# A change to a kernel

A Trainium2 kernel in raw Bass. Each change is traced through the code before it is run; then its result is given, and at the end why.

## The inputs

From the reference program:

~~~python
kernel_name = 'mk_seq_preln_d2_jaxref_r8_4d83df'
~~~

The reference program's inputs, by name, type and shape:

~~~text
L0_attn_x: float32 [4, 1024, 128]
L0_attn_W: float32 [128, 256]
L0_ffn_Wr: float32 [128, 8]
L0_ffn_br: float32 [8]
L0_ffn_ln_g: float32 [128]
L0_ffn_ln_b: float32 [128]
L0_ffn_W1: float32 [8, 128, 512]
L0_ffn_b1: float32 [8, 512]
L0_ffn_W2: float32 [8, 512, 128]
L0_ffn_b2: float32 [8, 128]
L1_attn_wq: float32 [128, 128]
L1_attn_wk: float32 [128, 128]
L1_attn_wv: float32 [128, 128]
L1_attn_wo: float32 [128, 128]
L1_ffn_router_w: float32 [128, 16]
L1_ffn_router_b: float32 [16]
L1_ffn_w1: float32 [16, 128, 256]
L1_ffn_b1: float32 [16, 256]
L1_ffn_w2: float32 [16, 256, 128]
L1_ffn_b2: float32 [16, 128]
~~~

## The kernel

This version passes the check below. Parts that the changes do not touch are left out, as marked.

~~~python
from contextlib import ExitStack
import concourse.bass as bass
from concourse import mybir
ALU = mybir.AluOpType
ACT = mybir.ActivationFunctionType
F32 = mybir.dt.float32
F16 = mybir.dt.float16
BF16 = mybir.dt.bfloat16
U32 = mybir.dt.uint32
AX_X = mybir.AxisListType.X
ds = bass.ds
P = 128
EPS = 1e-5
WS = 8.0
PBIAS = 6.931471805599453
def build(nc, L0_attn_x, L0_attn_W, L0_ffn_Wr, L0_ffn_br, L0_ffn_ln_g, L0_ffn_ln_b, L0_ffn_W1, L0_ffn_b1,
          L0_ffn_W2, L0_ffn_b2, L1_attn_wq, L1_attn_wk, L1_attn_wv, L1_attn_wo, L1_ffn_router_w,
          L1_ffn_router_b, L1_ffn_w1, L1_ffn_b1, L1_ffn_w2, L1_ffn_b2, out):
    B, S, D = L0_attn_x.shape
    NT = B * S // P
    TB = 4
    N = TB * P
    NB = NT // TB
    JT = S // P
    E0, _, F0 = L0_ffn_W1.shape
    E1, _, F1 = L1_ffn_w1.shape
    SCORE = 1.0 / float((D / 16) ** 0.5)
    assert D == P and NB == 2 * B and JT == 2 * TB and E0 * F0 == E1 * F1 and E0 == JT
    G = 2
    GT = NT // G
    GB = GT // TB
# ... lines 32 to 38 left out
    STEPS = NB * E1
# ... lines 40 to 42 left out
    with ExitStack() as ctx:
        def sb(name, shape, dt=F32):
            return ctx.enter_context(nc.sbuf_tensor(name, shape, dt))
        def sem(name):
            return ctx.enter_context(nc.semaphore(name))
        ps = ctx.enter_context(nc.psum_tensor("ps", [P, 8, N], F32))
        x = sb("x", [P, NT, D])
# ... lines 50 to 55 stand in the diff
        W_raw = sb("W_raw", [P, 2 * D])
        W_hi = sb("W_hi", [P, 2 * D], F16)
        W_lo = sb("W_lo", [P, 2 * D], F16)
        Wr = [sb("Wr0", [P, E0]), sb("Wr1", [P, E1])]
        br = [sb("br0", [P, E0]), sb("br1", [P, E1])]
        b1 = sb("b1", [P, E1, F1 // P])
        b2 = sb("b2", [E1, D])
# ... lines 63 to 69 left out
        w1_hi = sb("w1_hi", [P, EF], F16)
        w1_lo = sb("w1_lo", [P, EF], F16)
        w2_parts = sb("w2_parts", [P, W2_AT + EF // P, 2, P], F16)
# ... lines 73 to 76 left out
        pw_hi = sb("pw_hi", [P, 4, D], F16)
        pw_lo = sb("pw_lo", [P, 4, D], F16)
# ... lines 79 to 120 left out
        b1_rows = sb("b1_rows", [P, F0], F16)
        b2_rows = sb("b2_rows", [P, D], F16)
        qk_room = sb("qk_room", [P, 4 * S], F16)
        xs_t = sb("xs_t", [P, 2, TB, P])
        s_hi = sb("s_hi", [P, TB, NI0, P], F16)
        s_lo = sb("s_lo", [P, TB, NI0, P], F16)
        ysb = sb("ysb", [P, 2, N])
        xT32 = sb("xT32", [P, 2, N])
        wA = sb("wA", [P, 2, N])
        wB = sb("wB", [P, 2, N])
        wC = sb("wC", [P, 2, N])
        wD = sb("wD", [P, 2, N])
        hT = sb("hT", [P, 2, N])
        top = sb("top", [P, GT, 8])
        idx = sb("idx", [P, GT, 8], U32)
        idf = sb("idf", [P, GT, 8])
        den = sb("den", [P, GT])
        rden = sb("rden", [P, GT])
# ... lines 139 to 144 stand in the diff
        h32 = sb("h32", [P, 4, N])
        h_parts = sb("h_parts", [P, 2, QS, NI1, N], F16)
        h_hi, h_lo = h_parts[:, 0], h_parts[:, 1]
        qk = qk_room
        q_hi, q_lo, k_hi, k_lo = (qk[:, n * S:(n + 1) * S] for n in range(4))
        VC = D + 2
        v_hi = sb("v_hi", [P, JT, VC], F16)
        v_lo = sb("v_lo", [P, JT, VC], F16)
# ... lines 153 to 156 left out
        o_parts = ysb[:].rearrange("p a n -> p (a n)").bitcast(F16).rearrange("p (a j n) -> p a j n", a=2, j=JT)
# ... lines 158 to 165 left out
        xg = wA
        prob32 = [wA[:, 0, :], wA[:, 1, :], wB[:, 0, :], wB[:, 1, :]]
        xg_hi, xg_lo = (wB[:].rearrange("p a n -> p (a n)").bitcast(F16).rearrange("p (a q n) -> p a q n", a=2, q=2)[:, k]
                        for k in range(2))
        selq = wC[:, 0, :].bitcast(F16).rearrange("p (q n) -> p q n", q=2)
# ... lines 171 to 175 left out
        pr_hi = stage_b[:].bitcast(F16).rearrange("p (a k n) -> p a k n", a=2, k=JT)
# ... lines 177 to 224 left out
        pool_const = sem("pool_const")
        pool_zero = sem("pool_zero")
        consts = sem("consts")
        W_split = sem("W_split")
        W_hi_done = sem("W_hi_done")
# ... lines 230 to 250 left out
        c_ready = sem("c_ready")
# ... lines 252 to 271 left out
        qk_lo = sem("qk_lo")
# ... lines 273 to 277 left out
        p_exp = sem("p_exp")
# ... lines 279 to 288 left out
        o_hi_done = sem("o_hi_done")
        o_lo_done = sem("o_lo_done")
        wo_mm = sem("wo_mm")
        x3_done = sem("x3_done")
        x_in = L0_attn_x.rearrange("b (j p) d -> b p j d", p=P)
        x2_nat = x2_dram.rearrange("b (j p) d -> b p j d", p=P)
# ... lines 295 to 305 stand in the diff
            if not (isinstance(count, int) and count <= 0):
                engine.wait_ge(semaphore, count)
        PAIRS = QUADS // 2
        assert 2 * (PAIRS - 2) * N == EF
        @block.sync
        def _(sp):
            for b in range(B):
                sp.dma_start(x[:, JT * b:JT * (b + 1), :], x_in[b]).then_inc(in_x[b], 16)
                if b == 0:
                    sp.dma_start(W_raw[:], L0_attn_W).then_inc(in_W, 16)
# ... lines 316 to 337 left out
            for q in range(QUADS + 2):
                if q < QUADS:
# ... lines 340 to 344 left out
                    sp.dma_start(xs_t[:, q % 2], xs_dram[g][k * N:(k + 1) * N, :].rearrange("(t p) d -> p t d", p=P)).then_inc(in_xs[q % 2], 16)
                if q == 1:
                    sp.wait_ge(ew_lo, E0)
                    sp.dma_start(stage_a[:].rearrange("p (e f) -> p e f", e=E1), L1_ffn_w1.rearrange("e d f -> d e f")).then_inc(in_w1, 16)
                    sp.dma_start(stage_b[:].rearrange("p (e f) -> p e f", e=E1),
                                 L1_ffn_w2.rearrange("e (p c) d -> p e (c d)", p=P)).then_inc(in_w2, 16)
                if q >= 2:
                    g, k = (q - 2) // QG, (q - 2) % QG
                    sp.wait_ge(y_cp, 2 * (q - 1))
                    sp.dma_start(ys_dram[g][k * N:(k + 1) * N, :].rearrange("(t p) d -> p t d", p=P),
# ... lines 355 to 362 left out
            for i in range(NB):
                sp.wait_ge(acc_done, (i + 1) * E1)
                sp.dma_start(out_per[i // 2][:, (i % 2) * N:(i % 2 + 1) * N],
# ... lines 366 to 368 left out
        def _(pool):
            I32 = mybir.dt.int32
            nc.gpsimd.memset(ident[:], 0.0).then_inc(pool_zero, 1)
# ... lines 372 to 374 left out
            nc.gpsimd.iota(iota_i[:], [[1, E1]], channel_multiplier=0).then_inc(pool_zero, 1)
# ... lines 376 to 378 left out
            nc.gpsimd.memset(half[:], 0.5).then_inc(pool_const, 1)
            nc.gpsimd.memset(eps_c[:], EPS).then_inc(pool_const, 1)
            nc.gpsimd.memset(pbias_c[:], PBIAS).then_inc(pool_const, 1)
            nc.gpsimd.memset(ones_bf[:], 1.0).then_inc(pool_const, 1)
            nc.gpsimd.memset(ones8[:], 1.0).then_inc(pool_const, 1)
            pool.wait_ge(pool_zero, 7)
            nc.gpsimd.affine_select(out=ident[:], in_=ident[:], compare_op=ALU.not_equal, fill=1.0, base=0,
                                    pattern=[[-1, P]], channel_multiplier=1).then_inc(pool_const, 1)
            nc.gpsimd.affine_select(out=tri_bf[:], in_=tri_bf[:], compare_op=ALU.is_gt, fill=0.0, base=0,
                                    pattern=[[1, P]], channel_multiplier=-1).then_inc(pool_const, 1)
            nc.gpsimd.memset(notfirst[:, :, 0:1], 0.0).then_inc(pool_const, 1)
            nc.gpsimd.tensor_copy(iota_e[:], iota_i[:]).then_inc(pool_const, 1)
# ... lines 391 to 396 stand in the diff
            nc.gpsimd.memset(v_lo[:, :, D:VC], 0.0).then_inc(v_const, 1)
            pool.wait_ge(zinit, 16 * G * (ST // JT))
            for g in range(G):
                pool.wait_ge(pos_done, g + 1)
                for t in range(g * GT, (g + 1) * GT):
                    nc.gpsimd.indirect_dma_start(xs_dram[g], bass.IndirectOffsetOnAxis(pos[:, t:t + 1], 0), xn_tile(t),
# ... lines 403 to 410 left out
            nc.gpsimd.tensor_tensor(w1_lo[:].rearrange("d (e c p) -> d e c p", e=E1, c=NI1),
                                    stage_a[:].rearrange("d (e p c) -> d e c p", e=E1, c=NI1),
                                    w1_hi[:].rearrange("d (e c p) -> d e c p", e=E1, c=NI1), ALU.subtract).then_inc(ew_lo, 1)
            nc.gpsimd.tensor_tensor(w2_lo[:, W2_AT:], raw_w2, w2_hi[:, W2_AT:], ALU.subtract).then_inc(ew_lo, 1)
            nc.gpsimd.tensor_tensor(w2_lo[:, 0:W2_AT], raw_w2[:, EF // P - W2_AT:], w2_hi[:, 0:W2_AT],
                                    ALU.subtract).then_inc(ew_lo, 1)
            def probabilities(b):
                for v in range(1, 2 * JT, 2):
                    pool.wait_ge(p_hi_odd, b * JT + v // 2 + 1)
                    nc.gpsimd.tensor_tensor(pr_lo[:, v // JT, v % JT, :], prob32[v % 4], pr_hi[:, v // JT, v % JT, :],
                                            ALU.subtract).then_inc(p_lo_odd, 1)
# ... lines 422 to 424 left out
            def low_parts(f):
                for q in range(QS):
# ... lines 427 to 430 left out
                    nc.gpsimd.tensor_tensor(h_lo[:, q, 1, :], h32[:, (q % 2) * 2 + 1, :], h_hi[:, q, 1, :],
                                            ALU.subtract).then_inc(hlo_odd, 1)
# ... lines 433 to 436 left out
        def _(act):
            act.wait_ge(pool_const, POOL_CONSTS)
            act.wait_ge(in_W, 16)
            nc.scalar.mul(W_hi[:], W_raw[:], WS).then_inc(W_hi_done, 1)
            def deviations(variance, cols):
                nc.scalar.activation(sd[:, cols], variance, ACT.Sqrt, bias=eps_c[:]).then_inc(sqrt_done, 1)
# ... lines 443 to 449 left out
            everything = slice(0, NT)
            act.wait_ge(mv_ready, B)
            deviations(mv[:, :, 1], everything)
            for i in range(-4, NB):
                j = i + 1
                if 0 <= j < NB:
                    h = j % 2
                    act.wait_ge(hg_done, j + 1)
                    after(act, scanned, j - 1)
                    hidden, gates_in = ps[:, 4 + 2 * h, :], ps[:, 5 + 2 * h, :]
                    nc.scalar.activation(wA[:, h, :], gates_in, ACT.Sigmoid, scale=-1.0 / WS)
                    nc.scalar.activation(wB[:, h, :], gates_in, ACT.Sigmoid, scale=1.0 / WS)
                    nc.scalar.activation(wC[:, h, :], hidden, ACT.Sigmoid, scale=1.0 / WS)
                    nc.scalar.activation(wD[:, h, :], hidden, ACT.Identity, scale=1.0 / WS, bias=half[:]).then_inc(gates, 1)
                j = i + 3
                if 0 <= j < NB:
                    act.wait_ge(a_t, j + 1)
                    nc.scalar.copy(xT_hi[:, j * N:(j + 1) * N], ps[:, j % 2, :]).then_inc(a_hi, 1)
                j = i + 4
                if j < NB:
                    after(act, a_t, j - 1)
# ... lines 471 to 475 left out
            for i in range(NB):
                act.wait_ge(p_t, i + 1)
                after(act, rt_mm, i - 1)
# ... lines 479 to 484 left out
                nc.scalar.mul(w2_hi[:, W2_AT + i * NI0:W2_AT + (i + 1) * NI0], raw_w2[:, i * NI0:(i + 1) * NI0],
                              WS).then_inc(ew_hi, 1)
# ... lines 487 to 491 left out
            def features(q, par):
                act.wait_ge(xs_tr, q + 1)
                after(act, xglo_done, q - 1)
                nc.scalar.activation(xg[:, par, :], ps[:, par, :], ACT.Identity, scale=ln_g[:], bias=ln_b[:]).then_inc(xg_done, 1)
                act.wait_ge(xg_done, q + 1)
                after(act, s1_mm, (q - 1) * TB)
                nc.scalar.copy(xg_hi[:, par], xg[:, par, :]).then_inc(xghi_done, 1)
            def quad(q, par, next_features=True):
                for t in range(TB):
# ... lines 501 to 503 left out
                    after(act, s2_mm, q * TB + t - TB + 1)
                    nc.scalar.activation(s_hi[:, t].rearrange("p c n -> p (c n)"), ps[:, 2 + t, :],
                                         ACT.Relu).then_inc(shi_done, 1)
            def scaled_weights(k):
                for weights, loaded in ((stage_a, in_w1), (stage_b, in_w2)):
                    act.wait_ge(loaded, 32)
                    nc.scalar.mul(weights[:, ds(k * N, N)], weights[:, ds(k * N, N)], WS).then_inc(ew_scaled, 1)
            act.wait_ge(in_rows, 64)
            nc.scalar.mul(b1_rowsv, b1_rawv, WS).then_inc(rows_hi, 1)
            nc.scalar.mul(b2_rows[:], b2_raw, WS * WS).then_inc(rows_hi, 1)
# ... lines 514 to 522 left out
            def experts():
                def steps(f):
                    for q in range(QS):
                        s = f * QS + q
                        for ic in range(NI1):
# ... lines 528 to 531 left out
                            e = (f % (E1 // QS)) * QS + q
                            nc.scalar.activation(h32[:, slot, :], ps[:, slot, :], ACT.Gelu, scale=1.0 / WS,
# ... lines 534 to 542 left out
            nc.scalar.mul(pw_hi[:].rearrange("p n d -> p (n d)"), ps[:, 7, :], WS).then_inc(pw_hi_done, 1)
            def features_of(first, last, k, n):
                for i in range(first, last + 1):
                    if i < last:
                        after(act, transposed, k * NB + i - 1 if i >= 2 else 0)
                        normals(i, n).then_inc(normed, 1)
                    j = i - 1
                    if j >= first:
                        act.wait_ge(transposed, k * NB + j + 1)
                        if k == 1:
                            after(act, routed_mm, j - 1)
                            nc.scalar.copy(xT32[:, j % 2, :], ps[:, turn_bank(j, k), :]).then_inc(t32_made, 1)
                        nc.scalar.copy(xT_hi[:, j * N:(j + 1) * N], ps[:, turn_bank(j, k), :]).then_inc(hi_made, 1)
            act.wait_ge(s2_mm, QUADS * TB)
            act.wait_ge(ew_scaled, 2 * EF // N)
            nc.scalar.copy(w1_hi[:].rearrange("d (e c p) -> d e c p", e=E1, c=NI1),
                           stage_a[:].rearrange("d (e p c) -> d e c p", e=E1, c=NI1)).then_inc(ew_hi, 1)
            nc.scalar.copy(w2_hi[:, W2_AT:], raw_w2).then_inc(ew_hi, 1)
            nc.scalar.copy(w2_hi[:, 0:W2_AT], raw_w2[:, EF // P - W2_AT:]).then_inc(ew_hi, 1)
            def group_features(g):
                tiles = slice(g * GT, (g + 1) * GT)
                act.wait_ge(mv_ready, 2 * B + (g + 1) * (B // G))
                deviations(mv[:, tiles, 1], tiles)
                features_of(g * GB, (g + 1) * GB, 0, g + 2)
            def queries_keys(b):
                for m in range(4):
                    act.wait_ge(qk_mm, b * 4 + m + 1)
# ... lines 570 to 576 stand in the diff
                for qt in range(JT):
                    act.wait_ge(o_rcp, b * JT + qt + 1)
                    nc.scalar.activation(o32[:, qt, :], ps[:, 6 + qt % 2, 0:D], ACT.Identity,
                                         scale=osum[:, qt:qt + 1]).then_inc(o_norm, 1)
                act.wait_ge(o_norm, b * JT + JT)
                after(act, wo_mm, b)
                nc.scalar.copy(o_hi, o32[:]).then_inc(o_hi_done, 1)
            def probabilities(b):
                for u in range(2 * JT + 1):
                    if u < 2 * JT:
                        act.wait_ge(st_mm, b * 2 * JT + u + 1)
                        after(act, (p_lo_even, p_lo_odd)[u % 2], b * JT + u // 2 - 1)
                        nc.scalar.activation(prob32[u % 4], ps[:, u % 4, :], ACT.Exp, bias=pbias_c[:]).then_inc(p_exp, 1)
                    if u % 2 == 1:
                        v = u - 1
                        act.wait_ge(p_exp, b * 2 * JT + v + 1)
# ... lines 593 to 600 stand in the diff
            group_features(0)
            queries_keys(0)
            group_features(1)
            act.wait_ge(ew_lo, E0 + 3)
            probabilities(0)
            with act.Fori(1, B) as b:
# ... lines 607 to 613 left out
            def transposed_weights(g):
                for i in range(g * GB, (g + 1) * GB):
                    act.wait_ge(cT_mm, i + 1)
                    after(act, b2_mm, i - 1)
                    nc.scalar.copy(cT[0:E1, i % 2, :], ps[0:E1, 6 + i % 2, :]).then_inc(cT_cp, 1)
            for g in range(G):
                act.wait_ge(shifted1, g + 1)
                nc.scalar.activation(ex, exm, ACT.Exp).then_inc(exp_done, 1)
                if g > 0:
                    transposed_weights(g - 1)
            transposed_weights(G - 1)
# ... lines 625 to 633 stand in the diff
            def split_experts(first, last):
                for e in range(first, last):
                    sl, slots = slice(e * F0, (e + 1) * F0), slice(W2_AT + e * NI0, W2_AT + (e + 1) * NI0)
                    dve.wait_ge(ew_hi, e + 1)
                    STT(out=w1_lo[:, sl].rearrange("d (c p) -> d c p", c=NI0),
                        in0=stage_a[:, sl].rearrange("d (p c) -> d c p", c=NI0), scalar=WS,
                        in1=w1_hi[:, sl].rearrange("d (c p) -> d c p", c=NI0), op0=ALU.mult, op1=ALU.subtract)
                    STT(out=w2_lo[:, slots], in0=raw_w2[:, e * NI0:(e + 1) * NI0], scalar=WS, in1=w2_hi[:, slots], op0=ALU.mult,
                        op1=ALU.subtract).then_inc(ew_lo, 1)
            made, counted = [0], [0]
            def link(ins):
                made[0] += 1
                ins.then_inc(chain, 1)
                dve.wait_ge(chain, made[0])
            TT, TS, STT = nc.vector.tensor_tensor, nc.vector.tensor_scalar, nc.vector.scalar_tensor_tensor
# ... lines 649 to 657 left out
            def inverse_root(res, variance, cols, n):
                dve.wait_ge(sqrt_done, n)
                link(nc.vector.reciprocal(r0[:, cols], sd[:, cols]))
                link(TT(nt1[:, cols], r0[:, cols], r0[:, cols], ALU.mult))
                link(STT(out=nt2[:, cols], in0=variance, scalar=EPS, in1=nt1[:, cols], op0=ALU.add, op1=ALU.mult))
                link(TS(nt3[:, cols], nt2[:, cols], -0.5, 1.5, ALU.mult, ALU.add))
                link(TT(res[:, cols], r0[:, cols], nt3[:, cols], ALU.mult))
            def shift(cols):
                STT(out=nmr[:, cols], in0=mv[:, cols, 0], scalar=-1.0, in1=rs[:, cols], op0=ALU.mult,
                    op1=ALU.mult).then_inc(scale_ready, 1)
            everything = slice(0, NT)
            def normal(dst, t, scale):
                return TS(dst, x[:, t, :], mv[:, t, 0:1], scale[:, t:t + 1], ALU.subtract, ALU.mult)
# ... lines 671 to 676 stand in the diff
                if 0 <= i < NB:
                    h = i % 2
                    dve.wait_ge(gates, i + 1)
                    link(TT(wC[:, h, :], wC[:, h, :], wD[:, h, :], ALU.max))
                    link(TT(wB[:, h, :], wB[:, h, :], wC[:, h, :], ALU.mult))
                    after(dve, back_t, i - 1)
                    nc.vector.tensor_tensor_scan(hT[:, h, :], wA[:, h, :], wB[:, h, :], 0.0 if h == 0 else hT[:, 0, N - 1:N],
                                                 ALU.mult, ALU.add).then_inc(scanned, 1)
                    dve.wait_ge(scanned, i + 1)
                j = i + 2
                if 0 <= j < NB:
                    cols = slice(j * N, (j + 1) * N)
                    dve.wait_ge(a_hi, j + 1)
                    TT(xT_lo[:, cols], ps[:, j % 2, :], xT_hi[:, cols], ALU.subtract).then_inc(a_lo, 1)
                j = i - 1
                if j >= 0:
                    dve.wait_ge(back_t, j + 1)
                    xb = x[:, j * TB:(j + 1) * TB, :].rearrange("p t d -> p (t d)")
                    TT(xb, ps[:, 2 + j % 2, :], xb, ALU.add).then_inc(x_added, 1)
# ... lines 696 to 699 left out
            link(TT(nt1[:], rs[:], rs[:], ALU.mult))
            TT(ve[:], mv[:, :, 1], nt1[:], ALU.mult).then_inc(ve_ready, 1)
            inverse_root(rs2, ve[:], everything, 3)
            link(STT(out=unscale[:], in0=ve[:], scalar=EPS, in1=rs2[:], op0=ALU.add, op1=ALU.mult))
            link(TT(rs[:], rs[:], rs2[:], ALU.mult))
# ... lines 705 to 709 left out
            def over(ap, n, like):
                return ap.unsqueeze(2).to_broadcast([P, n, like])
            def route(g):
                tiles = slice(g * GT, (g + 1) * GT)
                dve.wait_ge(rt_mm, GB * (g + 1))
                raw = ps[:, 2 + g, 0:GT * E0].rearrange("p (t e) -> p t e", t=GT)
                link(TT(num0[:], raw, over(unscale[:, tiles], GT, E0), ALU.mult))
                link(TT(lg0[:], num0[:], br[0][:].unsqueeze(1).to_broadcast([P, GT, E0]), ALU.add))
                link(nc.vector.tensor_reduce(top0[:], lg0[:], AX_X, ALU.max))
                TT(exm0[:], lg0[:], over(top0[:], GT, E0), ALU.subtract).then_inc(shifted, 1)
                link(TT(eq0[:], lg0[:], over(top0[:], GT, E0), ALU.is_equal))
                iob = iom[:].unsqueeze(1).to_broadcast([P, GT, E0])
                link(TT(num0[:], eq0[:], iob, ALU.mult))
                link(nc.vector.tensor_reduce(first0[:], num0[:], AX_X, ALU.min))
                TT(oh_bf[:], iob, over(first0[:], GT, E0), ALU.is_equal).then_inc(oh_done, 1)
# ... lines 725 to 728 left out
                link(TS(gate[:, tiles], rden0[:], 1.0 / (WS * WS), None, ALU.mult))
            def sort_positions(g):
# ... lines 731 to 735 left out
                link(nc.vector.tensor_tensor_scan(flat(cum[:]), flat(notfirst[:]), flat(tot[:]), 0.0, ALU.mult, ALU.add))
                link(TT(big[:, :, 0:GT], cum[:, :, GT - 1:GT].to_broadcast([P, E0, GT]),
                        kf[:].unsqueeze(1).to_broadcast([P, E0, GT]), ALU.is_gt))
                link(nc.vector.tensor_reduce(ntile[:], big[:, :, 0:GT], AX_X, ALU.add))
                link(nc.vector.tensor_tensor_scan(ends[:], ones8[:], ntile[:], 0.0, ALU.mult, ALU.add))
                link(TT(starts[:], ends[:], ntile[:], ALU.subtract))
                link(TT(rank[:], cum[:], tot[:], ALU.subtract))
                link(TT(rank[:], before, rank[:], ALU.add))
                link(STT(out=rank[:], in0=starts[:].unsqueeze(2).to_broadcast([P, E0, GT]), scalar=float(P), in1=rank[:],
                         op0=ALU.mult, op1=ALU.add))
                link(TT(cum[:].rearrange("p e t -> p t e"), oh_bf[:], rank[:].rearrange("p e t -> p t e"), ALU.mult))
                link(nc.vector.tensor_reduce(posf[:], cum[:].rearrange("p e t -> p t e"), AX_X, ALU.add))
                nc.vector.tensor_copy(pos[:, g * GT:(g + 1) * GT], posf[:]).then_inc(pos_done, 1)
                link(TT(big[:].rearrange("p e j -> p j e"), ends[:].unsqueeze(1).to_broadcast([P, ST, E0]),
                        jf[:].unsqueeze(2).to_broadcast([P, ST, E0]), ALU.is_le))
                tiles = slice(g * ST, (g + 1) * ST)
# ... lines 752 to 755 left out
            dve.wait_ge(pool_const, POOL_CONSTS)
            link(TS(iom[:], iota_e[:, 0:E0], float(E0), None, ALU.subtract))
            link(TS(erow[ROW_LO:ROW_LO + E0, :], erow[ROW_LO:ROW_LO + E0, :], float(ROW_LO), None, ALU.subtract))
# ... lines 759 to 767 left out
            STT(out=b1_rowsv[low], in0=b1_rawv[low], scalar=WS, in1=b1_rowsv[low], op0=ALU.mult,
                op1=ALU.subtract).then_inc(rows_lo, 1)
            STT(out=b2_rows[low], in0=b2_raw[low], scalar=WS * WS, in1=b2_rows[low], op0=ALU.mult,
                op1=ALU.subtract).then_inc(rows_lo, 1)
            def features(q, par):
                dve.wait_ge(xghi_done, q + 1)
                TT(xg_lo[:, par], xg[:, par, :], xg_hi[:, par], ALU.subtract).then_inc(xglo_done, 1)
                after(dve, s2_mm, (q - 1) * TB)
                TS(selq[:, par].rearrange("p (t n) -> p t n", t=TB), over(texf[:, ds(q * TB, TB)], TB, P), erow[:], None,
                   ALU.is_equal).then_inc(sel_done, 1)
            def output(q, par, pair):
                dve.wait_ge(s2_mm, q * TB + 2 * pair + 2)
                if pair == 0:
                    after(dve, y_st[par], 16 * (q // 2) if isinstance(q, int) else (q - par) * 8)
# ... lines 782 to 785 left out
                TT(low, y[:, :, 0], low, ALU.add).then_inc(y_cp, 1)
            def quad(q, par, next_features=True):
                for t in range(TB):
# ... lines 789 to 793 left out
                    STT(out=s_lo[:, t].rearrange("p c n -> p (c n)"), in0=ps[:, 2 + t, :], scalar=0.0,
                        in1=s_hi[:, t].rearrange("p c n -> p (c n)"), op0=ALU.max, op1=ALU.subtract).then_inc(slo_done, 1)
# ... lines 796 to 806 left out
            def low_features(first, last, k):
                for i in range(first, last):
                    dve.wait_ge(hi_made, k * NB + i + 1)
                    cols = slice(i * N, (i + 1) * N)
                    TT(xT_lo[:, cols], ps[:, turn_bank(i, k), :], xT_hi[:, cols], ALU.subtract).then_inc(lo_made, 1)
            for g in range(G):
                for b in range(g * B // G, (g + 1) * B // G):
                    dve.wait_ge(gath[b], 16 * JT)
                    for t in range(b * JT, (b + 1) * JT):
                        ins = STT(out=x[:, t, :], in0=yg[:, t, :], scalar=gate[:, t:t + 1], in1=x[:, t, :], op0=ALU.mult, op1=ALU.add)
# ... lines 817 to 819 left out
                    if b == B - 2:
                        low_features(0, GB, 0)
                        dve.wait_ge(pw_hi_done, 1)
                        STT(out=pw_lo[:].rearrange("p n d -> p (n d)"), in0=ps[:, 7, :], scalar=WS,
                            in1=pw_hi[:].rearrange("p n d -> p (n d)"), op0=ALU.mult, op1=ALU.subtract).then_inc(pw_lo_done, 1)
                tiles = slice(g * GT, (g + 1) * GT)
                inverse_root(rs, mv[:, tiles, 1], tiles, g + 4)
                shift(tiles)
            def experts():
                def accumulate(s, q):
# ... lines 830 to 832 left out
                    for t in range(TB):
                        tile = (s // E1) * TB + t
                        xt = x[:, ds(tile, 1), :].rearrange("p a d -> p (a d)")
                        ins = nc.vector.scalar_tensor_tensor(out=xt, in0=ps[:, 4 + q, t * P:(t + 1) * P],
                                                             scalar=comb[:, ds(s * TB + t, 1)], in1=xt,
                                                             op0=ALU.mult, op1=ALU.add)
                    ins.then_inc(acc_done, 1)
                def steps(f):
                    for q in range(QS):
# ... lines 842 to 847 left out
                        nc.vector.tensor_tensor(h_lo[:, q, 0, :], h32[:, (q % 2) * 2, :], h_hi[:, q, 0, :],
                                                ALU.subtract).then_inc(hlo_done, 1)
# ... lines 850 to 854 left out
                for s in range(STEPS - LAG, STEPS):
                    accumulate(s, s % 2)
                dve.wait_ge(acc_done, STEPS)
            dve.wait_ge(v_const, 3)
            def queries_keys(b):
                for m in range(4):
# ... lines 861 to 867 stand in the diff
                    after(dve, st_mm, b * 2 * JT)
                if values:
                    after(dve, o_norm, (b - 1) * JT)
                for qt in range(JT):
                    if scores:
                        dve.wait_ge(sn_mm, b * JT + qt + 1)
                        pair = 2 * (qt % 2)
                        nc.vector.tensor_reduce(nmax[:, qt:qt + 1], ps[:, pair:pair + 2, :].rearrange("p a n -> p (a n)"),
                                                AX_X, ALU.max).then_inc(max_done, 1)
                    if values:
                        dve.wait_ge(pv_mm, (b - 1) * JT + qt + 1)
                        nc.vector.reciprocal(osum[:, qt:qt + 1], ps[:, 6 + qt % 2, D:D + 1]).then_inc(o_rcp, 1)
                    if scores:
                        dve.wait_ge(max_done, b * JT + qt + 1)
                        TS(dg[:, qt, :], ident[:], nmax[:, qt:qt + 1], -1.0, ALU.mult, ALU.mult).then_inc(diag_done, 1)
                if values:
                    dve.wait_ge(o_hi_done, b)
                    TT(o_lo, o32[:], o_hi, ALU.subtract).then_inc(o_lo_done, 1)
            def residual(b):
                dve.wait_ge(wo_mm, b + 1)
                STT(out=x[:, ds(b * JT, JT), :].rearrange("p j d -> p (j d)"), in0=ps[:, 6:8, :].rearrange("p a n -> p (a n)"),
                    scalar=1.0 / WS, in1=stage_a[:, ds(b * S, S)], op0=ALU.mult, op1=ALU.add).then_inc(x3_done, 1)
            def batch_statistics(b, tiles):
                if tiles.start == 0:
                    wait_alone(x3_done, b + 1)
                for t in range(JT)[tiles]:
                    ins = nc.vector.bn_stats(st8[:, t, :], x[:, ds(b * JT + t, 1), :].rearrange("p a d -> p (a d)"))
                if tiles.stop == JT:
                    ins.then_inc(stats, 1)
                    dve.wait_ge(mv_copied, b)
                    wait_alone(stats, b + 1)
                    for t in range(JT):
                        ins = nc.vector.bn_aggr(agg8[:, t, :], st8[:, t, :])
                    ins.then_inc(aggr, 1)
                    dve.wait_ge(aggr, b + 1)
                    nc.vector.tensor_copy(mv[:, ds(b * JT, JT), :], agg8[:]).then_inc(mv_copied, 1)
            def probabilities(b, previous=True):
                after(dve, pv_mm, b * JT)
                for v in range(0, 2 * JT, 2):
                    dve.wait_ge(p_exp, b * 2 * JT + v + 2)
                    nc.vector.tensor_copy(pr_hi[:, v // JT, v % JT + 1, :], prob32[(v + 1) % 4]).then_inc(p_hi_odd, 1)
# ... lines 909 to 924 stand in the diff
            dve.wait_ge(ew_lo, E0 + 3)
            probabilities(0, previous=False)
            dve.wait_ge(x2_in, 16 * B)
            with dve.Fori(1, B) as b:
                queries_keys(b)
                maxima(b)
                probabilities(b)
            maxima(B, scores=False)
            residual(B - 1)
            batch_statistics(B - 1, slice(0, JT))
# ... lines 935 to 937 left out
            def route_top(g):
                dve.wait_ge(routed_mm, GB * (g + 1))
                raw = ps[:, 4 + g, 0:GT * E1].rearrange("p (t e) -> p t e", t=GT)
                link(TT(lg, raw, br[1][:].unsqueeze(1).to_broadcast([P, GT, E1]), ALU.add))
# ... lines 942 to 947 left out
                TT(exm, lg, over(top[:, :, 0], GT, E1), ALU.subtract).then_inc(shifted1, 1)
                link(nc.vector.tensor_copy(idf[:], idx[:]))
                iob = iota_e[:].unsqueeze(1).to_broadcast([P, GT, E1])
                for k in range(4):
                    ins = TT(eqk[:, k], iob, over(idf[:, :, k], GT, E1), ALU.is_equal)
                link(ins)
                link(TT(eqk[:, 0:2], eqk[:, 0:2], eqk[:, 2:4], ALU.add))
                link(TT(eqk[:, 0], eqk[:, 0], eqk[:, 1], ALU.add))
                dve.wait_ge(exp_done, g + 1)
# ... lines 957 to 964 stand in the diff
                    ins = TS(cv, cw[:, g, k * TB:(k + 1) * TB, :], 1.0 / WS, None, ALU.mult)
                link(ins)
            for g in range(G):
                low_features(g * GB, (g + 1) * GB, 1)
                route_top(g)
            for i in range(NB):
                dve.wait_ge(b2_mm, i + 1)
                xb = x[:, i * TB:(i + 1) * TB, :].rearrange("p t d -> p (t d)")
                TT(xb, ps[:, b2_bank(i), :], xb, ALU.add).then_inc(b2_added, 1)
# ... lines 974 to 976 left out
        def _(pe):
            mm = nc.tensor.matmul
            def product(out, a, b, last=True):
                mm(out, a[0], b[0], start=True, stop=False)
                mm(out, a[0], b[1], start=False, stop=False)
                return mm(out, a[1], b[0], start=False, stop=last)
            pe.wait_ge(pool_const, POOL_CONSTS)
            def turn(src, bank, counted):
                for t in range(TB):
                    ins = nc.tensor.transpose(ps[:, bank, t * P:(t + 1) * P], src[t], ident[:])
                ins.then_inc(counted, 1)
            pe.wait_ge(W_split, 1)
            for i in range(-3, NB):
                if i >= 0:
                    pe.wait_ge(scanned, i + 1)
                    after(pe, x_added, i - 1)
                    turn([hT[:, i % 2, t * P:(t + 1) * P] for t in range(TB)], 2 + i % 2, back_t)
                j = i + 2
                if 0 <= j < NB:
                    pe.wait_ge(a_lo, j + 1)
                    after(pe, gates, j - 1)
                    xi = (xT_hi[:, j * N:(j + 1) * N], xT_lo[:, j * N:(j + 1) * N])
                    bank = 4 + 2 * (j % 2)
                    product(ps[:, bank, :], (W_hi[:, 0:D], W_lo[:, 0:D]), xi)
                    product(ps[:, bank + 1, :], (W_hi[:, D:2 * D], W_lo[:, D:2 * D]), xi).then_inc(hg_done, 1)
                j = i + 3
                if j < NB:
                    pe.wait_ge(n1, j + 1)
                    after(pe, a_lo, j - 1)
                    turn([xh[:, j % 2, t, :] for t in range(TB)], j % 2, a_t)
            def counts(g):
                pe.wait_ge(oh_done, g + 1)
                oh = oh_bf[:].rearrange("p t e -> p (t e)")
                mm(ps[:, 2 + g, 128:128 + GT * E0], tri_bf[:], oh, start=True, stop=True)
                mm(ps[:, 2 + g, 256:256 + GT * E0], ones_bf[:], oh, start=True, stop=True).then_inc(pre_mm, 1)
            pe.wait_ge(in_small, 16 * 8)
            pe.wait_ge(x_added, NB)
            for i in range(NB + 1):
                if i < NB:
                    pe.wait_ge(n2, i + 1)
                    after(pe, p_t32, i - 1)
                    turn([xn_tile(i * TB + t) for t in range(TB)], i % 2, p_t)
                j = i - 1
                if j >= 0:
                    pe.wait_ge(p_t32, j + 1)
                    for t in range(TB):
                        k = (j % GB) * TB + t
                        ins = mm(ps[:, 2 + j // GB, k * E0:(k + 1) * E0], xT32[:, j % 2, t * P:(t + 1) * P], Wr[0][:],
# ... lines 1025 to 1029 left out
            def turned(q, par):
                pe.wait_ge(in_xs[par], 16 * (q // 2 + 1) if isinstance(q, int) else (q - par) * 8 + 16)
                after(pe, xg_done, q - 1)
# ... lines 1033 to 1037 left out
            def hidden(q, t, par, expert):
# ... lines 1039 to 1041 left out
                after(pe, slo_done, q * TB + t - TB + 1)
                tok = slice(t * P, (t + 1) * P)
                for c in range(NI0):
                    w = ds((expert * NI0 + c) * P, P)
                    o = ps[:, 2 + t, c * P:(c + 1) * P]
                    product(o, (w1_hi[:, w], w1_lo[:, w]), (xg_hi[:, par, tok], xg_lo[:, par, tok]), last=False)
                    ins = mm(o, b1_rows[:, c * P:(c + 1) * P], selq[:, par, tok], start=False, stop=True)
                ins.then_inc(s1_mm, 1)
            def output(q, t, par, expert):
                pe.wait_ge(slo_done, q * TB + t + 1)
                if t % 2 == 0:
                    after(pe, y_cp, q * 2 + t // 2 - 1)
                o = ps[:, 6 + t // 2, (t % 2) * 2 * P:(t % 2 + 1) * 2 * P]
                for c in range(NI0):
                    w = ds(expert * NI0 + c + W2_AT, 1)
                    both = w2_parts[:, w].rearrange("p a h n -> p (a h n)")
                    mm(o, s_hi[:, t, c], both, start=c == 0, stop=False)
                    ins = mm(o[:, 0:P], s_lo[:, t, c], both[:, 0:P], start=False, stop=c == NI0 - 1)
                    if c == 0:
                        mm(o[:, 0:P], selq[:, par, t * P:(t + 1) * P], b2_rows[:], start=False, stop=False)
                ins.then_inc(s2_mm, 1)
            def quad(q, par, next_quad=True):
# ... lines 1064 to 1067 left out
                for t in range(TB):
# ... lines 1069 to 1073 left out
                    elif not (isinstance(q, int) and q == 0):
# ... lines 1075 to 1081 left out
            with pe.Fori(1, PAIRS - 1) as p:
                for par in range(2):
                    quad(p * 2 + par, par)
            quad(QUADS - 2, 0)
            quad(QUADS - 1, 1, next_quad=False)
            for t, expert in enumerate(experts_of(QUADS * TB - LAG, LAG)):
# ... lines 1088 to 1096 stand in the diff
                def first(f, q):
                    s = f * QS + q
                    blk = f // (E1 // QS)
                    e = (f % (E1 // QS)) * QS + q
                    xi = (xT_hi[:, ds(blk * N, N)], xT_lo[:, ds(blk * N, N)])
                    for ic in range(NI1):
# ... lines 1103 to 1105 left out
                        product(ps[:, (q % 2) * 2 + ic, :], (w1_hi[:, w], w1_lo[:, w]), xi).then_inc(g1_done, 1)
                def second(f, q):
                    s = f * QS + q - LAG
                    e = (f % (E1 // QS)) * QS + q
# ... lines 1110 to 1116 left out
                    for t in range(TB):
                        tok = slice(t * P, (t + 1) * P)
                        o = ps[:, 4 + q % 2, tok]
                        for ic in range(NI1):
                            both = w2_parts[:, ds(e * NI1 + ic, 1)].rearrange("p a h n -> p (a h n)")
                            mm(o, h_hi[:, buf, ic, tok], both[:, 0:P], start=ic == 0, stop=False)
                            mm(o, h_hi[:, buf, ic, tok], both[:, P:2 * P], start=False, stop=False)
                            ins = mm(o, h_lo[:, buf, ic, tok], both[:, 0:P], start=False, stop=ic == NI1 - 1)
                    ins.then_inc(g2_done, 1)
                pe.wait_ge(b2_added, GB)
# ... lines 1127 to 1138 left out
            for n in range(4):
                ins = nc.tensor.transpose(ps[:, 7, n * P:(n + 1) * P], pw_raw[:, n, :], ident[:])
            ins.then_inc(pw_t, 1)
            for i in range(GB):
                turned_block(i, 0)
            pe.wait_ge(pw_lo_done, 1)
            pe.wait_ge(lo_made, GB)
            def queries_keys(b):
                for m in range(4):
# ... lines 1148 to 1156 stand in the diff
                    pe.wait_ge(qk_hi, b * 4 + 4)
                    after(pe, p_exp, b * 2 * JT)
                if values:
# ... lines 1160 to 1171 stand in the diff
                            ins = mm(ps[:, 2 * (qt % 2) + h, :], q_hi[:, qt * P:(qt + 1) * P], k_hi[:, h * N:(h + 1) * N],
                                     start=True, stop=True)
                        ins.then_inc(sn_mm, 1)
                        if qt % 2 == 1 and qt // 2 < len(turned):
                            turned_block(turned[qt // 2], 0)
                    if values:
                        qh, t = qt // TB, qt % TB
                        if qt >= 2:
                            pe.wait_ge(o_norm, (b - 1) * JT + qt - 1)
                        o = ps[:, 6 + qt % 2, 0:VC]
                        for kt in range(JT):
                            ph, pl = pr_hi[:, qh, kt, t * P:(t + 1) * P], pr_lo[:, qh, kt, t * P:(t + 1) * P]
                            mm(o, ph, v_hi[:, kt, :], start=kt == 0, stop=False)
                            mm(o, ph, v_lo[:, kt, :], start=False, stop=False)
                            ins = mm(o, pl, v_hi[:, kt, :], start=False, stop=kt == JT - 1)
                        ins.then_inc(pv_mm, 1)
            def projected(b):
                pe.wait_ge(o_lo_done, b + 1)
                for j in range(JT):
                    ins = product(ps[:, 6 + j // TB, (j % TB) * P:(j % TB + 1) * P], (o_hi[:, j, :], o_lo[:, j, :]),
                                  (pw_hi[:, 3, :], pw_lo[:, 3, :]))
                ins.then_inc(wo_mm, 1)
            def shifted_scores(b, previous=True):
                pe.wait_ge(diag_done, b * JT + JT)
                pe.wait_ge(qk_lo, b * 4 + 4)
                for u in range(2 * JT):
                    qh, kt = u // JT, u % JT
                    if u >= 4:
                        pe.wait_ge(p_exp, b * 2 * JT + u - 3)
                    o = ps[:, u % 4, :]
                    kk, qq = slice(kt * P, (kt + 1) * P), slice(qh * N, (qh + 1) * N)
# ... lines 1203 to 1212 stand in the diff
                            cols = ds(b * S + (hc * TB + t) * P, P)
                            ins = product(ps[:, 4 + hc, t * P:(t + 1) * P], (xT_hi[:, cols], xT_lo[:, cols]),
                                          (pw_hi[:, 2, :], pw_lo[:, 2, :]))
                        ins.then_inc(vp_mm, 1)
            queries_keys(0)
            scores_and_values(0, values=False, turned=range(GB, NB))
            shifted_scores(0, previous=False)
# ... lines 1220 to 1224 left out
            scores_and_values(B, scores=False)
            projected(B - 1)
            pe.wait_ge(x3_done, B)
            for i in range(NB + 1):
# ... lines 1229 to 1231 left out
                if j >= 0:
                    pe.wait_ge(t32_made, j + 1)
                    for t in range(TB):
                        k = (j % GB) * TB + t
                        ins = mm(ps[:, 4 + j // GB, k * E1:(k + 1) * E1], xT32[:, j % 2, t * P:(t + 1) * P], Wr[1][:],
                                 start=True, stop=True)
                    ins.then_inc(routed_mm, 1)
            pe.wait_ge(lo_made, 2 * NB)
            for i in range(NB + 1):
                if i < NB:
                    g = i // GB
# ... lines 1243 to 1249 stand in the diff
                    pe.wait_ge(cT_cp, j + 1)
                    if j >= GB + 2:
                        pe.wait_ge(b2_added, j - 1)
                    for t in range(TB):
                        ins = mm(ps[:, b2_bank(j), t * P:(t + 1) * P], cT[0:E1, j % 2, t * P:(t + 1) * P], b2[:], start=True, stop=True)
                    ins.then_inc(b2_mm, 1)
# ... lines 1256 to 1278 left out
~~~

## The check

Each version is built for the chip and then run in the instruction-level simulator with its race detector on. The run must end, and the outputs must be finite and agree with the reference within bounds. A version can fail by a data race, a semaphore race, a deadlock, NaN or inf, wrong values, a read of memory that it has not written, or a refusal by the build. The simulator fills memory that was never written with NaN and refuses most reads of bytes that still belong to an earlier tile.

## Change 1, to the kernel above

~~~diff
--- before.py
+++ after.py
@@ -50,6 +50,7 @@
         xT_hi = sb("xT_hi", [P, NT * P], F16)
         xT_lo = sb("xT_lo", [P, NT * P], F16)
         ident = sb("ident", [P, P])
+        ident16 = sb("ident16", [P, P], F16)
         ones_bf = sb("ones_bf", [P, P], BF16)
         iota_i = sb("iota_i", [P, E1], mybir.dt.int32)
         iota_e = sb("iota_e", [P, E1])
@@ -139,6 +140,7 @@
         lg, exm, ex, num = (wC[:].rearrange("p a n -> p (a n)")[:, k * GT * E1:(k + 1) * GT * E1].rearrange("p (t e) -> p t e", e=E1)
                             for k in range(4))
         cw = wD[:].rearrange("p a n -> p (a n)")[:, 0:2 * GT * E1].rearrange("p (g t e) -> p g t e", g=2, e=E1)
+        cw_parts = wA[:, 0, :].bitcast(F16).rearrange("p (g a t e) -> p g a t e", g=2, a=2, e=E1)
         eqk = hT[:].rearrange("p a n -> p (a n)")[:, 0:4 * GT * E1].rearrange("p (k t e) -> p k t e", k=4, e=E1)
         comb = sb("comb", [P, NB * E1 * TB])
         cT = xT32
@@ -295,11 +297,13 @@
         x2_per = x2_dram.rearrange("b (e j) d -> b e (j d)", j=JT)
         out_per = out.rearrange("b (e j) d -> b e (j d)", j=JT)
         block = ctx.enter_context(nc.Block())
-        POOL_CONSTS = 12
+        POOL_CONSTS = 13
         assert NB == E0 and G == 2
         AHEAD = GB + 1
         def turn_bank(i, k):
             return i if k == 0 else i % 4
+        def qk_bank(m):
+            return 4 + m if m < 2 else m
         def b2_bank(i):
             return i if i < GB else 4 + i % 2
         def after(engine, semaphore, count):
@@ -391,6 +395,8 @@
             nc.gpsimd.tensor_copy(jf[:], ji[:]).then_inc(pool_const, 1)
             nc.gpsimd.tensor_copy(kf[:], ki[:]).then_inc(pool_const, 1)
             nc.gpsimd.tensor_copy(erow[:], erow_i[:]).then_inc(pool_const, 1)
+            pool.wait_ge(pool_const, 12)
+            nc.gpsimd.tensor_copy(ident16[:], ident[:]).then_inc(pool_const, 1)
             nc.gpsimd.memset(zeros, 0.0).then_inc(zeroed, 4)
             nc.gpsimd.memset(v_hi[:, :, D:D + 1], 1.0).then_inc(v_const, 1)
             nc.gpsimd.memset(v_hi[:, :, D + 1:VC], 0.0).then_inc(v_const, 1)
@@ -570,7 +576,7 @@
                     hc = m % 2
                     if m == 0:
                         after(act, st_mm, b * 2 * JT)
-                    nc.scalar.mul((q_hi if m < 2 else k_hi)[:, hc * N:(hc + 1) * N], ps[:, 4 + m, :],
+                    nc.scalar.mul((q_hi if m < 2 else k_hi)[:, hc * N:(hc + 1) * N], ps[:, qk_bank(m), :],
                                   SCORE / WS if m < 2 else 1.0 / WS).then_inc(qk_hi, 1)
             def normalised(b):
                 after(act, o_lo_done, b)
@@ -593,8 +599,8 @@
                         if v == 0:
                             after(act, pv_mm, b * JT)
                         nc.scalar.copy(pr_hi[:, v // JT, v % JT, :], prob32[v % 4]).then_inc(p_hi_even, 1)
-                    if u in (7, 9):
-                        hc = (u - 7) // 2
+                    if u in (5, 7):
+                        hc = (u - 5) // 2
                         act.wait_ge(vp_mm, b * 2 + hc + 1)
                         nc.scalar.mul(v_hi[:, hc * TB:(hc + 1) * TB, 0:D], ps[:, 4 + hc, :].rearrange("p (t d) -> p t d", t=TB),
                                       1.0 / WS).then_inc(vp_hi, 1)
@@ -625,9 +631,6 @@
             experts()
         @block.vector
         def _(dve):
-            dve.wait_ge(W_hi_done, 1)
-            nc.vector.scalar_tensor_tensor(out=W_lo[:], in0=W_raw[:], scalar=WS, in1=W_hi[:], op0=ALU.mult,
-                                           op1=ALU.subtract).then_inc(W_split, 1)
             def wait_alone(semaphore, value):
                 dve.wait_ge(semaphore, value)
                 nc.vector.memset(held[:], 0.0)
@@ -671,6 +674,9 @@
             for b in range(B):
                 dve.wait_ge(in_x[b], 16)
                 token_statistics(b)
+            dve.wait_ge(W_hi_done, 1)
+            nc.vector.scalar_tensor_tensor(out=W_lo[:], in0=W_raw[:], scalar=WS, in1=W_hi[:], op0=ALU.mult,
+                                           op1=ALU.subtract).then_inc(W_split, 1)
             inverse_root(rs, mv[:, :, 1], everything, 1)
             shift(everything)
             for i in range(-2, NB + 1):
@@ -861,7 +867,7 @@
                     dve.wait_ge(qk_hi, b * 4 + m + 1)
                     cols = slice((m % 2) * N, (m % 2 + 1) * N)
                     hi, lo = (q_hi, q_lo) if m < 2 else (k_hi, k_lo)
-                    STT(out=lo[:, cols], in0=ps[:, 4 + m, :], scalar=SCORE / WS if m < 2 else 1.0 / WS, in1=hi[:, cols],
+                    STT(out=lo[:, cols], in0=ps[:, qk_bank(m), :], scalar=SCORE / WS if m < 2 else 1.0 / WS, in1=hi[:, cols],
                         op0=ALU.mult, op1=ALU.subtract).then_inc(qk_lo, 1)
             def maxima(b, scores=True, values=True):
                 if scores:
@@ -909,16 +915,16 @@
                     dve.wait_ge(p_hi_even, b * JT + v // 2 + 1)
                     TT(pr_lo[:, v // JT, v % JT, :], prob32[v % 4], pr_hi[:, v // JT, v % JT, :],
                        ALU.subtract).then_inc(p_lo_even, 1)
-                    if v == 6 and previous:
+                    if v == 4 and previous:
                         residual(b - 1)
-                    if v in (8, 10):
-                        hc = (v - 8) // 2
+                    if v in (6, 8):
+                        hc = (v - 6) // 2
                         dve.wait_ge(vp_hi, b * 2 + hc + 1)
                         tiles = slice(hc * TB, (hc + 1) * TB)
                         STT(out=v_lo[:, tiles, 0:D], in0=ps[:, 4 + hc, :].rearrange("p (t d) -> p t d", t=TB), scalar=1.0 / WS,
                             in1=v_hi[:, tiles, 0:D], op0=ALU.mult, op1=ALU.subtract).then_inc(vp_lo, 1)
-                    if v >= JT and previous:
-                        batch_statistics(b - 1, slice(v - JT, v - JT + 2))
+                    if 6 <= v <= 12 and previous:
+                        batch_statistics(b - 1, slice(v - 6, v - 4))
             queries_keys(0)
             maxima(0, values=False)
             low_features(GB, NB, 0)
@@ -957,8 +963,9 @@
                 link(TT(num, ex, eqk[:, 0], ALU.mult))
                 link(nc.vector.tensor_reduce(den[:], num, AX_X, ALU.add))
                 link(nc.vector.reciprocal(rden[:], den[:]))
-                TT(cw[:, g], num, over(rden[:], GT, E1), ALU.mult).then_inc(c_ready, 1)
-                dve.wait_ge(c_ready, g + 1)
+                link(TT(cw[:, g], num, over(rden[:], GT, E1), ALU.mult))
+                link(nc.vector.tensor_copy(cw_parts[:, g, 0], cw[:, g]))
+                TT(cw_parts[:, g, 1], cw[:, g], cw_parts[:, g, 0], ALU.subtract).then_inc(c_ready, 1)
                 for k in range(GB):
                     i = g * GB + k
                     cv = comb[:, i * E1 * TB:(i + 1) * E1 * TB].rearrange("p (e t) -> p t e", t=TB)
@@ -1088,9 +1095,9 @@
                 output(QUADS - 1, TB - LAG + t, 1, expert)
             def turned_block(i, k):
                 pe.wait_ge(normed, k * NB + i + 1)
-                if i >= 4 and k == 0:
+                if i in (4, 5) and k == 0:
                     pe.wait_ge(qk_lo, i - 3)
-                elif i >= 4:
+                elif i >= 4 and k == 1:
                     pe.wait_ge(lo_made, NB + i - 3)
                 turn([xh[:, i % 2, t, :] for t in range(TB)], turn_bank(i, k), transposed)
             def experts():
@@ -1148,9 +1155,9 @@
                     if m < 2:
                         after(pe, vp_lo, b * 2)
                     else:
-                        after(pe, x3_done, b - 1)
+                        after(pe, p_exp, b * 2 * JT)
                     cols, w = ds(b * S + (m % 2) * N, N), m // 2
-                    product(ps[:, 4 + m, :], (pw_hi[:, w, :], pw_lo[:, w, :]),
+                    product(ps[:, qk_bank(m), :], (pw_hi[:, w, :], pw_lo[:, w, :]),
                             (xT_hi[:, cols], xT_lo[:, cols])).then_inc(qk_mm, 1)
             def scores_and_values(b, scores=True, values=True, turned=()):
                 if scores:
@@ -1160,12 +1167,11 @@
                     pe.wait_ge(p_lo_even, b * JT)
                     pe.wait_ge(p_lo_odd, b * JT)
                     pe.wait_ge(vp_lo, b * 2)
-                    if scores:
-                        pe.wait_ge(qk_lo, b * 4 + 4)
-                    else:
-                        pe.wait_ge(x3_done, b - 1)
+                    after(pe, x3_done, b - 1)
                 for qt in range(JT):
                     if scores:
+                        if qt == 1:
+                            pe.wait_ge(qk_lo, b * 4 + 4)
                         if qt >= 2:
                             pe.wait_ge(max_done, b * JT + qt - 1)
                         for h in range(2):
@@ -1203,10 +1209,10 @@
                     product(o, (k_hi[:, kk], k_lo[:, kk]), (q_hi[:, qq], q_lo[:, qq]), last=False)
                     mm(o, ones_bf[:], dg[:, qh * TB:(qh + 1) * TB, :].rearrange("p t q -> p (t q)"), start=False,
                        stop=True).then_inc(st_mm, 1)
-                    if u == 3 and previous:
+                    if u == 1 and previous:
                         projected(b - 1)
-                    if u in (5, 7):
-                        hc = (u - 5) // 2
+                    if u in (3, 5):
+                        hc = (u - 3) // 2
                         if not previous:
                             pe.wait_ge(lo_made, NB)
                         for t in range(TB):
@@ -1243,7 +1249,9 @@
                     pe.wait_ge(c_ready, g + 1)
                     after(pe, cT_cp, i - 1)
                     for t in range(TB):
-                        ins = nc.tensor.transpose(ps[0:E1, 6 + i % 2, t * P:(t + 1) * P], cw[:, g, (i % GB) * TB + t, :], ident[:])
+                        for part in range(2):
+                            ins = mm(ps[0:E1, 6 + i % 2, t * P:(t + 1) * P], cw_parts[:, g, part, (i % GB) * TB + t, :],
+                                     ident16[:], start=part == 0, stop=part == 1)
                     ins.then_inc(cT_mm, 1)
                 j = i - 1
                 if j >= 0:
~~~

### Trace

1. Hunks in order.
   - `ident16`: a new SBUF tensor [P,P] F16.
   - `cw_parts`: an F16 view of `wA[:, 0, :]`.
   - `POOL_CONSTS` goes 12 to 13; `qk_bank` puts keys in banks 2,3 instead of 6,7.
   - Pool waits for `pool_const` 12, then copies `ident` into `ident16`.
   - ACT reads q/k through `qk_bank`; its `v_hi` evacuation moves from u 7,9 to 5,7.
   - The DVE `W_lo` split moves after the token statistics; its q/k reads use `qk_bank`.
   - `residual` moves to v=4, `v_lo` to v=6,8, statistics to v=6..12.
   - `route_top` adds `cw_parts` and moves the `c_ready` increment.
   - PE: `turned_block` waits, key waits, the `qk_lo` wait at qt=1, an unconditional `x3_done` wait, `projected` at u=1, values at u=3,5, and two matmuls in place of the weight transpose.

2. Sizes. The asserts give JT=8, TB=4, N=512, E0=8, NB=8, B=4, NT=32, GT=16, GB=4. A hidden block `ps[:, 2+t, :]` holds NI0 blocks of 128, so NI0=4 and F0=512. `(q % 2) * 2 + ic` gives NI1=2 and F1=256, hence E1=4096/256=16. `wA[:, 0, :]` is 512 fp32 = 1024 fp16, and 1024/(2·2·16)=16=GT, so the rearrange gives the needed t. SBUF grows by 256 bytes per partition, which is small.

3. `pool_const` count: half, eps_c, pbias_c, ones_bf, ones8 (5), ident, tri_bf (7), notfirst (8), iota_e (9), jf, kf, erow (12). The wait for 12 is met only by all twelve, so `ident` is complete across the Q7 cores when it is copied. The copy is the thirteenth increment, and PE waits for `POOL_CONSTS` before any work, so `ident16` is written before it is read.

4. Can moving `W_split` hang? PE waits on `W_split`; the split waits on `W_hi_done`. ACT writes `W_hi` after `pool_const` 13 and `in_W`. The token statistics ahead of it wait on `in_x`, loaded by SP. Nothing printed before the split on DVE needs PE. The new instruction writes only `W_lo`, so `inverse_root` after it is unaffected.

5. Keys in banks 2,3, first trip b=0. Blocks 0..3 were turned into banks 0..3; PE runs `pe.wait_ge(lo_made, GB)` first, and `low_features` itself waited on `hi_made`, so both readers are finished. `after(pe, p_exp, 0)` vanishes legitimately.
   Middle trip b=2: banks 2,3 last held shifted scores of b=1, read only by ACT Exp; `p_exp` ≥ 32 covers all of them. Queries in banks 4,5 wait `vp_lo` ≥ 4, the last DVE read of the values.

6. Can the scores overwrite keys before they are read? At qt=0 PE writes banks 0,1, and waits for `qk_hi` b*4+4 plus `p_exp` b*16. At qt=1 it writes banks 2,3, now behind `pe.wait_ge(qk_lo, b * 4 + 4)`. The DVE low part waits `qk_hi` first, so this count covers both readers. At qt=0 DVE may still read bank 2 or 3 while PE is in 0 or 1, different banks, which the Trainium skill's PSUM page allows.

7. `turned_block` for i=6,7, k=0 has lost its wait. Banks 6,7 no longer hold keys. Bank 7 held the transposed projections; `pe.wait_ge(pw_lo_done, 1)` precedes, and `pw_lo` follows `pw_hi_done`. Bank 6 held expert outputs; their `y_cp` reads precede the stores, the gathers, the statistics and hence `normed`. Bank 4 waits `qk_lo` 1, bank 5 waits 2, matching m=0,1. For k=1 the condition is the old one.

8. Banks 6,7 against the attention outputs. For b=1, block 6 and 7 readers are covered by `pe.wait_ge(lo_made, NB)` in `shifted_scores(0)`, now at u=3 and still before any value product. For b=2, `after(pe, x3_done, b - 1)` demands 1: `residual(0)` was issued within `probabilities(1)`, so banks 6,7 are released and no cycle arises. At b=B the value is 3, given by `residual(2)` in `probabilities(3)`. The register form at b=1 asks for 0 and passes.

9. `projected(b-1)` at u=1 waits `o_lo_done` b, which DVE makes at the end of `maxima(b)`, before `probabilities(b)`. That needs `o_hi_done` from ACT, after all eight `o_norm`, so every reader of banks 6,7 is done. ACT needs only `o_rcp`, which DVE issues earlier in the same loop. No loop forms. `residual` at v=4 then waits `wo_mm` b, which PE posts after u=1.

10. Values. PE writes bank 4 after score u=3 and bank 5 after u=5; the queries there were released by `qk_lo` b*4+4 at the head. ACT at u=5 waits `st_mm` for u=5, then `vp_mm` 2b+1, already ahead in PE's order. Before writing `v_hi` it passed `pv_mm` b*8 at u=1 (v=0), so the old readers are gone. DVE's `v_lo` at v=6,8 waits `vp_hi` and began with the same `pv_mm` wait. For b=0, `lo_made` 8 needs `low_features(GB, NB, 0)`, which precedes `probabilities(0)` on DVE; no deadlock.

11. Statistics: v=6 gives slice(0,2), 8 gives (2,4), 10 gives (4,6), 12 gives (6,8). The first has start 0 and waits `x3_done` alone after `residual` at v=4; the last has stop 8 and closes the batch. All eight tiles are covered once, and `aggr` of the previous batch has released `st8`.

12. `cw_parts` over `prob32[0]`. Its readers are the ACT copy to `pr_hi` and the DVE subtract; DVE waited `p_hi_even` each time, so ACT is finished, and DVE's own reads precede by far and through later waits. Pool reads only the odd slots, which are not `wA[:, 0]`. The g=0 and g=1 halves are disjoint bytes, so PE reading g=0 does not meet DVE writing g=1.
   The removed `c_ready` wait guarded `comb`'s read of `cw`; the linked `TT(cw...)` now guards it. The high copy is linked before the subtract reads it, and `c_ready` is posted by that last write.

13. The matmul pair: stationary [128,16] F16, moving `ident16` [128,128], output [16,128] fp32 in bank 6 or 7. Both operands are fp16 in SBUF. Part 0 sets `start`, part 1 accumulates; the next t's `start` clears bits over the bank, but earlier columns are complete and keep their data, as the skill's PSUM page states. hi+lo of weights at most about 1 keeps roughly 22 bits.

14. Weighing: each moved bank has a wait counting its last reader, and no cycle appeared. The riskiest new access is PE's key product into banks 2,3 with scores over it at qt=1, closed by `p_exp` b*16 and `qk_lo` b*4+4. Lines left out (the PE loop body, other uses of `wA`) carry the residual doubt. The forecast is a pass.

Verdict before the run: it passes the check (chance of passing: 87 in 100).

### Result

The version passed the check.

## Why change 1 passed

A near version failed with a data race:

~~~text
RaceCondition: Single-core race (core 0)
READ(ident) without proper synchronization with prior op WRITE(ident) which is Pool instruction #19, but this READ is only synchronized with Pool instructions through #13.
Prior Instruction I-178 :  PL TensorScalarAffineSelect out=[dt.float32@ident_set:[[128, 128], [1, 128]]] in=[R[Pool_val_1065353216_179], dt.float32@ident_set:[[128, 128], [1, 128]]] base=0 pattern=[[-1, 128]] channel_multiplier=1 compare_op=AluOpType.not_equal fill_value=nan  update:S[pool_const]++1
Current Instruction I-187 :  PL TensorCopy out=[dt.float16@ident16_set:[[128, 128], [1, 128]]] in=[dt.float32@ident_set:[[128, 128], [1, 128]]]  update:S[pool_const]++1
~~~

From that version to this one:

~~~diff
--- before.py
+++ after.py
@@ -396,4 +396,5 @@
             nc.gpsimd.tensor_copy(kf[:], ki[:]).then_inc(pool_const, 1)
             nc.gpsimd.tensor_copy(erow[:], erow_i[:]).then_inc(pool_const, 1)
+            pool.wait_ge(pool_const, 12)
             nc.gpsimd.tensor_copy(ident16[:], ident[:]).then_inc(pool_const, 1)
             nc.gpsimd.memset(zeros, 0.0).then_inc(zeroed, 4)
~~~

The place that could most easily break is the new Pool copy `nc.gpsimd.tensor_copy(ident16[:], ident[:])`. It reads `ident`, which the earlier Pool `affine_select` rewrites, and that select posts `pool_const`. The preceding wait, `pool.wait_ge(pool_zero, 7)`, covers only the fills before the select.

The added `pool.wait_ge(pool_const, 12)` holds the copy. Twelve increments come before it: five memsets, two selects, `notfirst`, and the copies to `iota_e`, `jf`, `kf` and `erow`. Only all twelve reach 12, so the select is complete.

The near version differs in that line alone. Its message names I-178, the select, as Pool instruction #19, and I-187, the copy, as synchronized with Pool only through #13.

The deciding rule, from the message and the Trainium skill's GPSIMD page, is that Pool program order is not proof of completion: the next Pool instruction is not held back until the earlier one completes. The page documents stale reads where a different core wrote; here both operands start at partition 0, so each core reads its own share. Harm on a chip is unclear and was not run.

In the kernel before the change the select stood too, but its printed cross-engine users waited for `POOL_CONSTS`, then 12. With 13, they also wait for the copy.

The trace in hindsight. Step 3 decided it: it counted twelve increments and concluded that `ident` is complete "across the Q7 cores when it is copied", which is the protection the near version lacks. One clause is false: step 9's "ACT needs only `o_rcp`" leaves out the `o_lo_done` and `wo_mm` waits printed in `normalised`. Both count work of earlier batches, so its conclusion that no loop forms stands. The run settles, for the simulator, the doubts of step 14 about "Lines left out (the PE loop body, other uses of `wA`)". Step 4 rested partly on the unprinted body of `token_statistics`, and step 2 read NI1 from the slot index. Ordering on a chip was not run.

To carry over. When a change adds a Pool instruction that reads a buffer an earlier Pool instruction wrote, find a wait that covers the writer, such as one on the writer's own semaphore, or an explicit drain between them; for a wait, count every increment that can reach its value, since a wait covering only still earlier fills does not order the pair.
